# A change to a kernel

A Trainium2 kernel in raw Bass. Each change is traced through the code before it is run; then its result is given, and at the end why.

## The inputs

From the reference program:

~~~python
kernel_name = 'mk_gnn_preln_d2_gnn_r8_5d7da8'
~~~

The reference program's inputs, by name, type and shape:

~~~text
x: float32 [6250, 512]
src: int32 [100000]
dst: int32 [100000]
edge_attr_4: float32 [100000, 4]
edge_attr_8: float32 [100000, 8]
L0_gnn_W0: float32 [512, 512]
L0_gnn_b0: float32 [512]
L0_gnn_lw0: float32 [512, 512]
L0_gnn_lb0: float32 [512]
L0_gnn_g0: float32 [512]
L0_gnn_be0: float32 [512]
L0_gnn_W1: float32 [512, 512]
L0_gnn_b1: float32 [512]
L0_gnn_lw1: float32 [512, 512]
L0_gnn_lb1: float32 [512]
L0_gnn_g1: float32 [512]
L0_gnn_be1: float32 [512]
L0_gnn_pw: float32 [512, 512]
L0_gnn_pb: float32 [512]
L1_gnn_W_up0: float32 [128, 128]
L1_gnn_W_up1: float32 [128, 128]
L1_gnn_W_mlp1: float32 [8, 64]
L1_gnn_W_mlp2: float32 [64, 64]
L1_gnn_W_mlp3: float32 [64, 64]
L1_gnn_W_mlp4: float32 [64, 512]
L1_gnn_W_out0: float32 [256, 128]
L1_gnn_W_out1: float32 [256, 128]
~~~

## The kernel

This version passes the check below. Parts that the changes do not touch are left out, as marked.

~~~python
from contextlib import ExitStack
import concourse.bass as bass
from concourse import mybir
P = 128
N, D, E = 6250, 512, 100000
NW = (N + P - 1) // P
NPAD = NW * P
TAIL = N - (NW - 1) * P
NT = 784
NG = NT // 2
NB = 8
NF = 4
NU = 4
KC = D // P
HID = 64
RB = 8
# ... lines 17 to 23 left out
F16 = mybir.dt.float16
I32 = mybir.dt.int32
X = mybir.AxisListType.X
def build(nc, a, out):
    with ExitStack() as ctx:
        def sb(name, shape, dt=F32):
            return ctx.enter_context(nc.sbuf_tensor(name, shape, dt))
        def sem(name):
# ... lines 32 to 38 stand in the diff
        up_d = dram("up_d", (NPAD, D))
        ext_d = dram("ext_d", (2, NG))
        rng_d = dram("rng_d", (NW, 2), I32)
        bank = [ctx.enter_context(nc.psum_tensor(f"bank{i}", [P, D], F32)) for i in range(8)]
        src_i = sb("src_i", [P, NT], I32)
        dst_f = sb("dst_f", [P, NT])
        y_t = sb("y_t", [P, NT * 4])
        ident = sb("ident", [P, P])
# ... lines 47 to 50 left out
        rdeg = sb("rdeg", [P, NW])
        dinv = sb("dinv", [P, NW])
        dinv2 = sb("dinv2", [P, NW])
        rng = sb("rng", [1, 2 * NW], I32)
# ... lines 55 to 61 stand in the diff
        w1 = sb("w1", [2 * RB, P])
# ... lines 63 to 68 stand in the diff
        ring_h = ring[:, :].bitcast(F16).rearrange("p (b k n) -> p b k n", b=NB, k=2)
        ring_u = ring[:, 0:NU * 2 * D].rearrange("p (b k n) -> p b k n", b=NU, k=2)
        early = [ring[:, i * NT:(i + 1) * NT] for i in range(5)]
        dst_i, hi_i, lo_i = (t.bitcast(I32) for t in early[0:3])
        hi_f, lo_f = early[3:5]
        dst_g = ring[0:NG // 4, 5 * NT:5 * NT + 1024].bitcast(I32)
# ... lines 75 to 85 stand in the diff
        rcol_i = sb("rcol_i", [NW, 2], I32)
        iota_i = sb("iota_i", [P, P], I32)
        pid_i = sb("pid_i", [P, 1], I32)
        pid = sb("pid", [P, 1])
        ef = sb("ef", [2 * RB, 2, D])
# ... lines 91 to 96 stand in the diff
        t32 = sb("t32", [P, 2, D])
        tout = sb("tout", [P, 2, 2 * D], F16)
        st = sb("st", [P, 2, 6])
        mv = sb("mv", [P, 2, 8])
        ohp = sb("ohp", [P, NB, 2, P], F16)
# ... lines 102 to 109 left out
        AT = sb("AT", [P, 8, P])
# ... lines 111 to 113 left out
        xs = sb("xs", [P, D])
        xT = sb("xT", [P, KC, P])
        xw = sb("xw", [P, D])
# ... lines 117 to 124 stand in the diff
        q2 = hB[:, 0, 0:256].rearrange("p (k n) -> p k n", k=2)
        q0 = hB[:, 1, :].rearrange("p (b k n) -> p b k n", b=2, k=2)
        mA, mB, mT = agg, hw, AT
        def s(name):
            return sem(name)
        s_edge, s_small, s_big = s("edges_in"), s("small_weights_in"), s("big_weights_in")
        s_gext, s_extst, s_extld, s_rst, s_rld = (s("ext_ready"), s("ext_stored"), s("ext_loaded"),
                                                  s("ranges_stored"), s("ranges_loaded"))
        s_cst, s_wz, s_wsc, s_rcol = s("constants_ready"), s("weights_zeroed"), s("weights_scaled"), s("ranges_ready")
        ef_in = [s(f"ef_in{i}") for i in range(2)]
# ... lines 135 to 140 stand in the diff
        t_st = [s(f"table0_stored{i}") for i in range(2)]
        n_st1, n_sd1, n_rs1, n_h, n_st2, n_sd2, n_rs2, n_t, n_out = (
            s("norm_stats1"), s("norm_std1"), s("norm_scale1"), s("norm_relu"), s("norm_stats2"),
            s("norm_std2"), s("norm_scale2"), s("norm_table_scaled"), s("norm_table_ready"))
        n_g, n_t32, n_hi = s("norm_times_g"), s("norm_table_f32"), s("norm_table_high")
        def peeled(eng, stages):
            depth = max(d for d, _ in stages)
            for w in range(depth + 1):
                for d, f in stages:
                    if w - d >= 0:
                        f(w - d)
            with eng.Fori(depth + 1, NW) as w:
                for d, f in stages:
                    f(w - d)
            for w in range(NW, NW + depth):
                for d, f in stages:
                    if w - d < NW:
                        f(w - d)
        def after(eng, sm, w, per=1):
            if isinstance(w, int):
                if w > 0:
                    eng.wait_ge(sm, w * per)
            else:
                eng.wait_ge(sm, w * per)
# ... lines 165 to 172 left out
        def window_range(eng, w):
            at = w * 2
# ... lines 175 to 191 left out
            with eng.Fori(2, NW - 1) as w:
                window(w)
            window(NW - 1)
# ... lines 195 to 204 stand in the diff
        G = [gcn_sems(0), gcn_sems(1)]
        w_bank = [[bank[2], bank[3]], [bank[7], bank[5]]]
        m_bank = [bank[4], bank[6]]
        M = {k: s("tp_" + k) for k in (
            "idx_ready", "w_done", "w13", "t2", "q0", "p2", "u_used", "w_read", "onehot", "seg_done",
            "sum_done", "mA", "mB", "turned", "mT_a", "mT_b", "o_done", "x1_in", "out_ready", "stored")}
# ... lines 211 to 213 left out
        def _(sp):
# ... lines 215 to 220 left out
            sp.dma_start(wo[:, 0:2, :], a["W_out0"].rearrange("(c p) n -> p c n", p=P)).then_inc(s_small, 16)
            sp.dma_start(wo[:, 2:4, :], a["W_out1"].rearrange("(c p) n -> p c n", p=P)).then_inc(s_small, 16)
            sp.wait_ge(s_wz, 3)
            for t, k, n in ((w1, "W_mlp1", RB), (w2, "W_mlp2", HID), (w3, "W_mlp3", HID)):
                for h in range(2):
                    sp.dma_start(t[h * n:(h + 1) * n, h * HID:(h + 1) * HID], a[k]).then_inc(s_small, 16)
            for h in range(2):
                for c, f in enumerate((0, 2, 1, 3)):
                    sp.dma_start(w4[h * HID:(h + 1) * HID, c * P:(c + 1) * P],
# ... lines 230 to 243 stand in the diff
                        sp.wait_ge(n_h, j * 2 - 1 + b)
                    sp.dma_start(xin[:, b, :], a["x"][bass.ds((j * 2 + b) * P, P), :]).then_inc(x_in[b], 16)
            def store_table(j):
                for b in range(2):
                    sp.wait_ge(n_out, j * 2 + 1 + b)
                    sp.dma_start(tab_d[0][bass.ds((j * 2 + b) * P, P), :], tout[:, b, :]).then_inc(t_st[b], 16)
# ... lines 250 to 254 left out
            sp.dma_start(xin[0:TAIL, 0, :], a["x"][N - TAIL:N, :]).then_inc(x_in[0], 16)
            store_table(NW // 2 - 1)
            sp.wait_ge(n_out, NW)
            sp.dma_start(tab_d[0][(NW - 1) * P:, :], tout[:, 0, :]).then_inc(t_st[0], 16)
            sp.wait_ge(t_st[0], 16 * (NW // 2 + 1))
            sp.wait_ge(t_st[1], 16 * (NW // 2))
            for L in range(2):
# ... lines 262 to 265 left out
                def store_r(w, S=S):
                    sp.wait_ge(S["relu_done"], w + 1)
                    sp.dma_start(rows(r0_d, w), r[:, :]).then_inc(S["r_stored"], 16)
                def store_tab(w, S=S):
# ... lines 270 to 280 left out
                def store_x1(w, S=S):
                    sp.wait_ge(S["x1_ready"], w + 1)
                    sp.dma_start(rows(x1_d, w), x1[:, :]).then_inc(S["x1_stored"], 16)
                def store_up(w, S=S):
                    sp.wait_ge(S["up_ready"], w + 1)
                    sp.dma_start(rows(up_d, w), uo[:, :]).then_inc(S["up_stored"], 16)
                c = sp.alloc_register(f"sp_gcn{L}_count")
                sp.reg_mov(c, 1)
                def relay(w, S=S, c=c):
                    lo, hi = window_range(sp, w)
                    with sp.Fori(lo, hi) as g:
                        n = sp.snap(c)
                        def arrived(b):
                            sp.wait_ge(S["got"][b], sp.snap((n + (NF - 1)) // NF * 32))
                            sp.nop().then_inc(S["arrived"], 1)
                            sp.reg_add(c, c, 1)
                        pick(sp, sp.snap(n % NF), 0, NF, arrived)
                def load_ef(j):
                    for b in range(2):
                        if not isinstance(j, int) or j > 0:
                            sp.wait_ge(m1, j * 2 - 1 + b)
# ... lines 302 to 320 stand in the diff
                lo, hi = window_range(sp, w)
                with sp.Fori(lo, hi) as g:
                    n = sp.snap(c)
                    def load(b):
                        sp.wait_ge(M["w_done"], n)
                        sp.reg_add(c, c, 1)
                        sp.dma_start(hid[:, b, :], hid_d[bass.ds(g, 1), :, :].rearrange("g p e -> p (g e)")).then_inc(
                            M["hid_in"][b], 16)
                    pick(sp, sp.snap(n % 2), 0, 2, load)
            def load_x1(w):
                after(sp, M["out_ready"], w)
                sp.dma_start(xw[:, :], rows(x1_d, w)).then_inc(M["x1_in"], 16)
            def store_out(w):
                sp.wait_ge(M["out_ready"], w + 1)
                if isinstance(w, int) and w == NW - 1:
                    sp.dma_start(out[N - TAIL:N, :], x1[0:TAIL, :]).then_inc(M["stored"], 16)
                else:
                    sp.dma_start(rows(out, w), x1[:, :]).then_inc(M["stored"], 16)
            peeled(sp, [(0, hidden), (2, store_out), (1, load_x1)])
            sp.wait_ge(M["stored"], 16 * NW)
        @block.gpsimd
        def _(g_):
            g_.iota(iota_i[:, :], [[1, P]], base=0, channel_multiplier=0).then_inc(s_cst, 1)
            g_.iota(pid_i[:, :], [[1, 1]], base=0, channel_multiplier=1).then_inc(s_cst, 1)
            g_.iota(asc_i[:, :], [[1, NG]], base=1, channel_multiplier=0).then_inc(s_cst, 1)
# ... lines 346 to 351 stand in the diff
            def norm_tiles(j, bs):
                for b in bs:
                    g_.wait_ge(n_t, j * 2 + 1 + b)
                    g_.tensor_tensor(tn[:, b, :], tn[:, b, :], bia["g0"][:, :], ALU.mult).then_inc(n_g, 1)
                for b in bs:
                    g_.wait_ge(n_hi, j * 2 + 1 + b)
                    g_.tensor_tensor(tout[:, b, D:], t32[:, b, :], tout[:, b, 0:D], ALU.subtract).then_inc(n_out, 1)
            looped(g_, lambda j: norm_tiles(j, (0, 1)), NW // 2)
            norm_tiles(NW // 2, (0,))
            def gathers(S, table, name, buffers, ring_v, idx_t, idx_by_pool):
# ... lines 362 to 365 left out
                def body(w):
                    lo, hi = window_range(g_, w)
                    with g_.Fori(lo, hi) as g:
                        n = g_.snap(c)
                        if idx_by_pool:
                            g_.wait_ge(S["u_used"], n)
# ... lines 372 to 376 left out
                        def gather(b):
# ... lines 378 to 381 left out
                            for k in range(2):
                                g_.indirect_dma_start(ring_v[:, b, k, :], None, table,
                                                      bass.IndirectOffsetOnAxis(idx_t[:, b, k:k + 1], 0)).then_inc(S["got"][b % len(S["got"])], 16)
                        pick(g_, g_.snap(n % buffers), 0, buffers, gather)
                peeled(g_, [(0, body)])
            g_.wait_ge(s_edge, 64)
            g_.wait_ge(s_rld, 16)
            g_.wait_ge(t_st[0], 16 * (NW // 2 + 1))
            g_.wait_ge(t_st[1], 16 * (NW // 2))
            gathers(G[0], tab_d[0], "gcn0", NB, ring_h, idx, False)
            g_.wait_ge(G[0]["tab_stored"], 16 * NW)
            gathers(G[1], tab_d[1], "gcn1", NB, ring_h, idx, False)
            g_.wait_ge(G[1]["up_stored"], 16 * NW)
            gathers(M, up_d, "tp", NU, ring_u, idx, True)
        @block.scalar
        def _(ac):
            ac.wait_ge(s_small, 16 * (len(bia) + 4 + 6 + 8))
            ac.mul(w1[:, :], w1[:, :], RB ** -0.5)
            for t in (w2, w3):
                ac.mul(t[:, :], t[:, :], SILU_2MOM * HID ** -0.5)
            ac.mul(w4[:, 0:3 * P], w4[:, 0:3 * P], SILU_2MOM * HID ** -0.5)
            ac.mul(w4[:, 3 * P:], w4[:, 3 * P:], SILU_2MOM * HID ** -0.5 * 3 ** -0.5)
            ac.mul(wup[:, :, :], wup[:, :, :], P ** -0.5)
# ... lines 405 to 412 stand in the diff
                    ac.activation(mv[:, b, 2:3], mv[:, b, 1:2], ACT.Sqrt, bias=eps[:, 0:1]).then_inc(n_sd1, 1)
                for b in bs:
                    ac.wait_ge(n_rs1, base + 1 + b)
                    ac.activation(hrel[:, b, :], xin[:, b, :], ACT.Relu, bias=mv[:, b, 4:5],
                                  scale=mv[:, b, 3:4]).then_inc(n_h, 1)
# ... lines 418 to 420 left out
                for b in bs:
                    ac.wait_ge(n_rs2, base + 1 + b)
                    ac.activation(tn[:, b, :], hrel[:, b, :], ACT.Identity, bias=mv[:, b, 4:5],
                                  scale=mv[:, b, 3:4]).then_inc(n_t, 1)
                for b in bs:
                    ac.wait_ge(n_t32, base + 1 + b)
                    after(ac, t_st[b], j, 16)
                    ac.copy(tout[:, b, 0:D], t32[:, b, :]).then_inc(n_hi, 1)
# ... lines 429 to 431 left out
            for L in range(2):
# ... lines 433 to 441 left out
                def copy_at(w, S=S):
# ... lines 443 to 452 left out
                def std(w, S=S):
                    ac.wait_ge(S["stats"], w + 1)
                    ac.activation(mv[:, 0, 2:3], mv[:, 0, 1:2], ACT.Sqrt, bias=eps[:, 0:1]).then_inc(S["std"], 1)
                def scaled(w, S=S):
                    ac.wait_ge(S["scale"], w + 1)
                    ac.activation(tn[:, 0, :], r[:, :], ACT.Identity, bias=mv[:, 0, 4:5],
                                  scale=mv[:, 0, 3:4]).then_inc(S["tn"], 1)
                def high(w, S=S):
# ... lines 461 to 467 left out
                def relu_h(w, S=S):
                    ac.wait_ge(S["scale"], w + 1)
                    after(ac, S["h_turned"], w)
                    ac.activation(hrel[:, 0, :], x1[:, :], ACT.Relu, bias=mv[:, 0, 4:5],
                                  scale=mv[:, 0, 3:4]).then_inc(S["h_ready"], 1)
                def copy_hT(w, S=S):
                    ac.wait_ge(S["h_turned"], w + 1)
                    after(ac, S["up_done"], w)
                    ac.copy(hT[:, :, :], bank[6][:, :].rearrange("p (c n) -> p c n", c=4)).then_inc(S["hT_ready"], 1)
                def up_out(w, S=S):
                    ac.wait_ge(S["up_done"], w + 1)
                    after(ac, S["up_stored"], w, 16)
                    ac.copy(uo[:, :], bank[7][:, :]).then_inc(S["up_ready"], 1)
# ... lines 481 to 486 left out
                def act2(j):
                    for b in range(2):
                        ac.wait_ge(m2, j * 2 + 1 + b)
                        if not isinstance(j, int) or j > 0:
                            ac.wait_ge(m3, j * 2 - 1 + b)
# ... lines 492 to 500 stand in the diff
                else:
                    peeled(ac, [(1, self_high), (2, copy_at), (4, copy_xT), (6, copy_hT), (7, up_out), (3, relu_r), (5, std),
                                (5, relu_h), (0, aggregate)])
# ... lines 504 to 510 stand in the diff
            def weigh(g):
                n = ac.snap(c)
                def pair(u):
                    b = u % 2
                    ac.wait_ge(M["u_used"], n + (NU - 2))
                    ac.copy(yg[:, b, :], y_t[:, bass.ds(g * 8, 8)])
                    ac.drain()
                    ac.wait_ge(M["got"][u], ac.snap((n + (NU - 1)) // NU * 32))
                    for k in range(2):
                        ins = ac.mul(q0[:, b, k, :], ring_u[:, u, k, P:2 * P], yg[:, b, 4 * k + 1:4 * k + 2])
                    ins.then_inc(M["q0"], 1)
                    ac.wait_ge(M["w_done"], n + 2)
                    ac.wait_ge(M["u_used"], n + (NU - 1))
                    for k in range(2):
                        ins = ac.mul(w13[:, k, :], w_bank[k][0][:, 0:2 * P], yg[:, b, 4 * k:4 * k + 1])
                    ins.then_inc(M["w13"], 1)
                    ac.wait_ge(M["t2"], n)
                    ac.wait_ge(M["seg_done"], n)
                    for k in range(2):
                        for m in range(3):
                            ins = ac.mul(msg[:, b, k, 1, P + m * P:2 * P + m * P], t2[:, k, :],
# ... lines 532 to 560 left out
        def _(ve):
            ve.wait_ge(s_edge, 64)
            ve.tensor_scalar(hi_i[:, :], dst_i[:, :], 7, None, ALU.arith_shift_right)
            ve.tensor_scalar(lo_i[:, :], dst_i[:, :], 127, None, ALU.bitwise_and)
            ve.tensor_copy(dst_f[:, :], dst_i[:, :])
            for h in range(2):
                dg = dst_g[:, :].rearrange("p (q e) -> p q e", q=4)
                ve.tensor_reduce(ext[:, h, :], dg, X, ALU.min if h == 0 else ALU.max)
            ve.drain()
# ... lines 570 to 576 stand in the diff
            ve.tensor_copy(wlo[:, :], wlo_i[:, :])
            ve.drain()
            ve.tensor_scalar(ident[:, :], iota[:, :], pid[:, 0:1], None, ALU.is_equal)
            ve.wait_ge(s_small, 16 * (len(bia) + 4 + 6 + 8))
# ... lines 581 to 585 left out
            ve.drain()
            ve.scalar_tensor_tensor(out=rtmp2[:, :], in0=extb[:, 1, :], scalar=wlo[:, 0:1], in1=rtmp[:, :],
                                    op0=ALU.is_ge, op1=ALU.mult)
            ve.drain()
            ve.tensor_reduce(rcol[:, 5:6], rtmp2[:, :], X, ALU.max)
            ve.drain()
            ve.tensor_scalar(rcol[:, 6:7], rcol[:, 5:6], -1.0, float(NG), ALU.mult, ALU.add)
            ve.scalar_tensor_tensor(out=rtmp2[:, :], in0=extb[:, 0, :], scalar=rcol[:, 4:5], in1=asc[:, :],
                                    op0=ALU.is_lt, op1=ALU.mult)
            ve.drain()
            ve.tensor_scalar(rcol[:, 0:1], rcol[:, 6:7], float(NG - 2), None, ALU.min)
            ve.tensor_reduce(rcol[:, 5:6], rtmp2[:, :], X, ALU.max)
            ve.drain()
            ve.scalar_tensor_tensor(out=rcol[:, 1:2], in0=rcol[:, 0:1], scalar=2.0, in1=rcol[:, 5:6],
# ... lines 600 to 621 stand in the diff
                        ve.wait_ge(oh_used, j * 2 - 1 + b)
                    at = bass.ds((j * 2 + b) * 8, 8)
                    ve.tensor_tensor(ohl[:, b, :, :], iota[:, :].unsqueeze(1).broadcast_to([P, 8, P]),
                                     lo_f[:, at].unsqueeze(2).broadcast_to([P, 8, P]), ALU.is_equal)
                    ve.tensor_tensor(ohh[:, b, :, :], iota[:, 0:NW].unsqueeze(1).broadcast_to([P, 8, NW]),
                                     hi_f[:, at].unsqueeze(2).broadcast_to([P, 8, NW]), ALU.is_equal).then_inc(oh_rdy, 1)
# ... lines 628 to 631 left out
            ve.reciprocal(dinv[:, :], rdeg[:, :])
            ve.drain()
            ve.tensor_tensor(dinv2[:, :], dinv[:, :], dinv[:, :], ALU.mult)
            for L in range(2):
                ve.tensor_scalar(dup[:, L, :], dinv[:, :], bound[:, L, 6:7], None, ALU.mult)
                ve.tensor_scalar(dse[:, L, :], dinv[:, :], bound[:, L, 5:6], None, ALU.mult)
# ... lines 638 to 643 stand in the diff
                return ve.bn_aggr(mv[:, b, 0:2], st[:, b, :])
            def scale(b, dcol=None):
                ve.reciprocal(mv[:, b, 3:4], mv[:, b, 2:3])
                ve.drain()
                if dcol is not None:
                    ve.tensor_tensor(mv[:, b, 3:4], mv[:, b, 3:4], dcol, ALU.mult)
                    ve.drain()
                return ve.scalar_tensor_tensor(out=mv[:, b, 4:5], in0=mv[:, b, 0:1], scalar=-1.0, in1=mv[:, b, 3:4],
                                               op0=ALU.mult, op1=ALU.mult)
            def affine(b, dst, g, be, dcol):
                ve.tensor_tensor(tn[:, b, :], tn[:, b, :], g[:, :], ALU.mult)
                ve.drain()
                return ve.scalar_tensor_tensor(out=dst, in0=be[:, :], scalar=dcol, in1=tn[:, b, :],
                                               op0=ALU.mult, op1=ALU.add)
            def norm_tiles(base, j, bs):
                for b in bs:
                    ve.wait_ge(x_in[b], (j + 1) * 16)
                    stats(xin[:, b, :], b).then_inc(n_st1, 1)
# ... lines 662 to 679 left out
            for L in range(2):
# ... lines 681 to 684 left out
                def onehots(w, S=S, c=c):
                    lo, hi = window_range(ve, w)
                    ve.drain()
# ... lines 688 to 697 left out
                    ve.drain()
                    ve.tensor_scalar(iota_w[:, :], iota_w[:, :], float(P), None, ALU.add)
                def self_rows(w, S=S, L=L):
                    ve.wait_ge(S["self_high"], w + 1)
                    after(ve, S["turned"], w)
                    ve.scalar_tensor_tensor(out=hw[:, :], in0=tw[:, D:], scalar=col(rse[:, L, :], w), in1=hw0[:, :],
                                            op0=ALU.mult, op1=ALU.add)
                    ve.drain()
# ... lines 706 to 711 stand in the diff
                    ve.tensor_copy(AT[:, 4:8, :], bank[2][:, :].rearrange("p (c n) -> p c n", c=4)).then_inc(S["at_b"], 1)
                def add_bias(w, S=S, L=L):
                    ve.wait_ge(S["dense_done"], w + 1)
                    after(ve, S["relu_done"], w)
                    ve.tensor_tensor(yb[:, :], bank[3][:, :], bia["b0" if L == 0 else "b1"][:, :],
                                     ALU.add).then_inc(S["y_read"], 1)
                def second_norm(w, S=S):
                    ve.wait_ge(S["relu_done"], w + 1)
                    stats(r[:, :], 0).then_inc(S["stats"], 1)
                    ve.wait_ge(S["std"], w + 1)
                    scale(0, col(dup[:, 1, :], w)).then_inc(S["scale"], 1)
                    ve.wait_ge(S["tn"], w + 1)
                    affine(0, t32[:, 0, :], bia["g1"], bia["be1"], col(dup[:, 1, :], w)).then_inc(S["t32"], 1)
                    ve.wait_ge(S["high"], w + 1)
                    ve.tensor_tensor(tout[:, 0, D:], t32[:, 0, :], tout[:, 0, 0:D], ALU.subtract).then_inc(S["tout"], 1)
                def project_in(w, S=S):
                    ve.wait_ge(S["relu_done"], w + 1)
                    ve.wait_ge(S["r0_in"], (w + 1) * 16)
                    after(ve, S["xs_turned"], w)
                    ve.tensor_tensor(xs[:, :], r[:, :], r0w[:, :], ALU.add).then_inc(S["xs_ready"], 1)
                def residual(w, S=S):
                    ve.wait_ge(S["x_in"], (w + 1) * 16)
                    ve.wait_ge(S["proj_done"], w + 1)
                    after(ve, S["x1_stored"], w, 16)
                    after(ve, S["h_ready"], w)
                    ve.tensor_tensor(x1[:, :], bank[5][:, :], bia["pb"][:, :], ALU.add)
                    ve.drain()
                    ve.tensor_tensor(x1[:, :], x1[:, :], xw[:, :], ALU.add).then_inc(S["x1_ready"], 1)
                    ve.drain()
                    stats(x1[:, :], 0).then_inc(S["stats"], 1)
# ... lines 742 to 748 stand in the diff
            ve.reg_mov(c, 1)
            ve.wait_ge(G[1]["x1_stored"], 16 * NW)
            ve.wait_ge(G[1]["up_ready"], NW)
            ve.nop().then_inc(M["u_used"], NU)
            ve.nop().then_inc(M["w_read"], 1)
            ve.tensor_copy(iota_w[:, :], iota[:, :])
            lo_r, hi_r = ve.alloc_register("dve_tp_lo"), ve.alloc_register("dve_tp_hi")
            def messages(g):
                n = ve.snap(c)
                def pair(ub):
# ... lines 759 to 767 left out
                    ve.drain()
# ... lines 769 to 774 left out
                    for k in range(2):
                        ins = ve.tensor_tensor(t2[:, k, :], w_bank[k][1][:, 0:P], u[:, k, 0:P], ALU.mult)
                    ins.then_inc(M["t2"], 1)
                    ve.drain()
                    for k in range(2):
                        ins = ve.tensor_tensor(msg[:, b, k, 1, 0:P], q2[:, k, :], w_bank[k][1][:, P:2 * P], ALU.mult)
                    ins.then_inc(M["w_read"], 1)
                    ve.wait_ge(M["w13"], n + 1)
                    for k in range(2):
                        ve.tensor_tensor(msg[:, b, k, 0, 0:P], w13[:, k, 0:P], u[:, k, 0:P], ALU.mult)
                        ins = ve.tensor_tensor(msg[:, b, k, 0, P:].rearrange("p (m u) -> p m u", m=3),
# ... lines 786 to 824 left out
            ve.drain()
# ... lines 826 to 829 left out
        def _(pe):
            pe.wait_ge(s_wsc, 1)
            def touch(t, n, start):
                return pe.matmul(t, zeros[:, 0:P], zeros[:, 0:n], start=start, stop=not start, skip_group_check=True)
            def degrees(j, b):
                pe.wait_ge(oh_rdy, j * 2 + 1 + b)
                for t in range(8):
                    ins = pe.matmul(bank[6][:, 0:NW], ohl[:, b, t, :], ohh[:, b, t, :], start=False, stop=False,
                                    skip_group_check=True)
                ins.then_inc(oh_used, 1)
            def histogram(j):
                degrees(j, 0)
                degrees(j, 1)
# ... lines 843 to 849 stand in the diff
                S = G[L]
                WC, WL = (W["W0"], W["lw0"]) if L == 0 else (W["W1"], W["lw1"])
                c = pe.alloc_register(f"pe_gcn{L}_count")
                pe.reg_mov(c, 1)
                pe.nop().then_inc(S["used"], NB)
                pe.nop().then_inc(S["arrived"], NF)
                def edge_sum(w, S=S, c=c):
# ... lines 857 to 859 left out
                    with pe.Fori(lo, hi) as g:
                        n = pe.snap(c)
                        pe.wait_ge(S["arrived"], n + NF)
                        at = pe.snap(n % NB * 2)
                        for k in range(2):
                            for h in range(2):
                                ins = pe.matmul(bank[0][:, :], ohp_k[:, bass.ds(at + k, 1), :].rearrange("p b n -> p (b n)"),
                                                ring_k[:, bass.ds((at + k) * 2 + h, 1), :].rearrange("p b n -> p (b n)"),
                                                start=False, stop=False, skip_group_check=True)
                        ins.then_inc(S["used"], 1)
                        pe.reg_add(c, c, 1)
                    touch(bank[0][:, :], D, False).then_inc(S["sum_done"], 1)
                def turn(w, S=S):
# ... lines 873 to 875 left out
                    for i in range(8):
                        sr = (agg if i < 4 else hw)[:, (i % 4) * P:(i % 4 + 1) * P]
                        ins = pe.transpose(bank[1 + i // 4][:, (i % 4) * P:(i % 4 + 1) * P], sr, ident[:, :])
                    ins.then_inc(S["turned"], 1)
                def dense(w, S=S, WC=WC, WL=WL):
# ... lines 881 to 883 left out
                    for i in range(8):
                        ins = pe.matmul(bank[3][:, :], AT[:, i, :], (WC if i < 4 else WL)[:, i % 4, :],
                                        start=(i == 0), stop=(i == 7))
                    ins.then_inc(S["dense_done"], 1)
                def turn_xs(w, S=S):
                    pe.wait_ge(S["xs_ready"], w + 1)
                    after(pe, S["xT_ready"], w)
                    for i in range(4):
                        ins = pe.transpose(bank[4][:, i * P:(i + 1) * P], xs[:, i * P:(i + 1) * P], ident[:, :])
                    ins.then_inc(S["xs_turned"], 1)
                def project(w, S=S):
                    pe.wait_ge(S["xT_ready"], w + 1)
                    after(pe, S["x1_ready"], w)
                    for i in range(4):
                        ins = pe.matmul(bank[5][:, :], xT[:, i, :], W["pw"][:, i, :], start=(i == 0), stop=(i == 3))
                    ins.then_inc(S["proj_done"], 1)
                def turn_h(w, S=S):
                    pe.wait_ge(S["h_ready"], w + 1)
                    after(pe, S["hT_ready"], w)
                    for i in range(4):
                        sr = hrel[:, 0, 0:P] if i == 0 else hrel[:, 0, P:].rearrange("p (u m) -> p m u", m=3)[:, i - 1, :]
                        ins = pe.transpose(bank[6][:, i * P:(i + 1) * P], sr, ident[:, :])
                    ins.then_inc(S["h_turned"], 1)
                def up(w, S=S):
                    pe.wait_ge(S["hT_ready"], w + 1)
                    after(pe, S["up_ready"], w)
                    for i in range(4):
                        ins = pe.matmul(bank[7][:, i * P:(i + 1) * P], hT[:, i, :], wup[:, min(i, 1), :], start=True, stop=True)
# ... lines 912 to 926 left out
                def layer3(j):
                    for b in range(2):
# ... lines 929 to 931 left out
                        if isinstance(j, int):
                            pe.wait_ge(a1, min(2 * j + 6, NG // 4))
                        else:
                            pe.wait_ge(a1, j * 2 + 6)
                        pe.matmul(bank[4 + b][:, :], w3[:, :], hB[:, b, :], start=True, stop=True).then_inc(m3, 1)
                if L == 0:
                    peeled(pe, [(2, layer2), (0, edge_sum), (1, turn), (3, layer3), (2, dense), (0, layer1),
                                (4, lambda w: None)])
                    pe.wait_ge(a3, NG // 4)
# ... lines 941 to 944 left out
            pe.wait_ge(G[1]["up_ready"], NW)
            pe.wait_ge(G[1]["agg_ready"], NW)
            pe.wait_ge(G[1]["x1_ready"], NW)
            pe.nop().then_inc(M["w_done"], 2)
            pe.nop().then_inc(M["seg_done"], 2)
            def edge_weights(n, b):
                pe.wait_ge(M["hid_in"][b], 16 if isinstance(n, int) else pe.snap((n + 1) // 2 * 16))
                pe.wait_ge(M["w_read"], n)
# ... lines 953 to 960 stand in the diff
                pe.wait_ge(M["p2"], n + 1)
                for k in range(2):
                    for h in range(2):
                        ins = pe.matmul(bank[h][:, :], oh[:, b, k, :], msg[:, b, k, h, :], start=False, stop=False,
                                        skip_group_check=True)
                ins.then_inc(M["seg_done"], 1)
            def turn_m(w):
# ... lines 968 to 972 left out
                for i in range(8):
                    sr = (mA if i < 4 else mB)[:, (i % 4) * P:(i % 4 + 1) * P]
                    ins = pe.transpose(m_bank[i // 4][:, (i % 4) * P:(i % 4 + 1) * P], sr, ident[:, :])
                ins.then_inc(M["turned"], 1)
            def out_product(w):
# ... lines 978 to 980 left out
                for i in range(4):
# ... lines 982 to 984 left out
                    ins = pe.matmul(o, mT[:, second, :], wo[:, 1 if i == 0 else 3, :], start=False, stop=True)
# ... lines 986 to 1049 left out
~~~

## The check

Each version is built for the chip and then run in the instruction-level simulator with its race detector on. The run must end, and the outputs must be finite and agree with the reference within bounds. A version can fail by a data race, a semaphore race, a deadlock, NaN or inf, wrong values, a read of memory that it has not written, or a refusal by the build. The simulator fills memory that was never written with NaN and refuses most reads of bytes that still belong to an earlier tile.

## Change 1, to the kernel above

~~~diff
--- before.py
+++ after.py
@@ -32,7 +32,7 @@
             return ctx.enter_context(nc.semaphore(name))
         def dram(name, shape, dt=F32):
             return nc.dram_tensor(name, shape, dt).ap()
-        hid_d = dram("hid_d", (NG, P, P))
+        hid_d = dram("hid_d", (NG, P, 2 * P), F16)
         tab_d = [dram("tab0_d", (NPAD, 2 * D), F16), dram("tab1_d", (NPAD, 2 * D), F16)]
         r0_d = dram("r0_d", (NPAD, D))
         x1_d = dram("x1_d", (NPAD, D))
@@ -55,7 +55,8 @@
         dup = sb("dup", [P, 2, NW])
         dse = sb("dse", [P, 2, NW])
         rse = sb("rse", [P, 2, NW])
-        bound = sb("bound", [P, 2, 8])
+        bound = sb("bound", [P, 4, 8])
+        peak = sb("peak", [P, 12])
         dense_w = sb("dense_w", [P, 5, KC, D])
         W = {k: dense_w[:, i, :, :] for i, k in enumerate(("W0", "lw0", "W1", "lw1", "pw"))}
         wup = sb("wup", [P, 2, P])
@@ -63,6 +64,8 @@
         w2 = sb("w2", [P, P])
         w3 = sb("w3", [P, P])
         w4 = sb("w4", [P, D])
+        w4h = sb("w4h", [P, D], F16)
+        w4l = sb("w4l", [P, D], F16)
         wo = sb("wo", [P, 4, P])
         bia = {k: sb("v_" + k, [P, D]) for k in ("b0", "lb0", "g0", "be0", "b1", "lb1", "g1", "be1", "pb")}
         ring = sb("ring", [P, NB * 2 * D])
@@ -75,11 +78,6 @@
         ohl = sb("ohl", [P, 2, 8, P], BF16)
         ohh = sb("ohh", [P, 2, 8, NW], BF16)
         ext = sb("ext", [NG // 4, 2, 4])
-        extb = sb("extb", [NW, 2, NG])
-        asc = sb("asc", [NW, NG])
-        asc_i = sb("asc_i", [NW, NG], I32)
-        rtmp = sb("rtmp", [NW, NG])
-        rtmp2 = sb("rtmp2", [NW, NG])
         wlo = sb("wlo", [NW, 1])
         wlo_i = sb("wlo_i", [NW, 1], I32)
         rcol = sb("rcol", [NW, 8])
@@ -91,6 +89,8 @@
         hA = sb("hA", [P, 2, D])
         hB = sb("hB", [P, 2, D])
         hC = sb("hC", [P, 2, D])
+        hH = sb("hH", [P, 2, D], F16)
+        hL = sb("hL", [P, 2, D], F16)
         xin = sb("xin", [P, 2, D])
         hrel = sb("hrel", [P, 2, D])
         tn = sb("tn", [P, 2, D])
@@ -117,8 +117,13 @@
         x1 = sb("x1", [P, D])
         hT = sb("hT", [P, KC, P])
         uo = sb("uo", [P, D])
+        ones, absw, diag = AT[:, 0, :], AT[:, 1:4, :], AT[:, 4:6, :]
+        extb = tout[0:NW, :, :].rearrange("p b n -> p (b n)").bitcast(F32)[:, 0:2 * NG].rearrange("p (a g) -> p a g", a=2)
+        asc, asc_i, rtmp, rtmp2 = (t[0:NW, 0:NG] for t in (xw, x1, uo, xs))
+        asc_i = asc_i.bitcast(I32)
         msg = dense_w[:, 0:2, :, :].rearrange("p a (k h) n -> p a k h n", k=2)
-        hid = hC[:, 0, 0:256].rearrange("p (b n) -> p b n", b=2)
+        hid = hC[:, 0, 0:256].bitcast(F16).rearrange("p (b n) -> p b n", b=2)
+        ef_all = dense_w[:, 1:5, :, :].rearrange("p a c n -> p (a c n)")[:, 0:2 * RB * NG]
         yg = hC[:, 1, 0:16].rearrange("p (b n) -> p b n", b=2)
         w13 = hA[:, 0, :].rearrange("p (k n) -> p k n", k=2)
         t2, q1 = (hA[:, 1, i * 256:(i + 1) * 256].rearrange("p (k n) -> p k n", k=2) for i in range(2))
@@ -135,6 +140,10 @@
         hid_out = [s(f"hid_out{i}") for i in range(2)]
         m1, m2, m3 = s("radial1_sum"), s("radial2_sum"), s("radial3_sum")
         a1, a2, a3 = s("radial1_act"), s("radial2_act"), s("radial3_act")
+        h_hi, h_lo = s("hidden_high"), s("hidden_low")
+        p_ef, p_efm, p_abs, p_diag, p_sum, p_scale, p_w4h = (
+            s("edge_feats_in"), s("edge_feats_peak"), s("radial_abs"), s("peaks_diagonal"), s("peaks_spread"),
+            s("hidden_scales"), s("w4_high"))
         oh_rdy, oh_used = s("degree_onehot_ready"), s("degree_onehot_used")
         deg_sum, deg_ready, deg_sq = s("degree_summed"), s("dinv_ready"), s("degree_root")
         x_in = [s(f"x_in{i}") for i in range(2)]
@@ -195,10 +204,12 @@
         block = ctx.enter_context(nc.Block())
         def gcn_sems(L):
             names = ("used", "onehot", "arrived", "sum_done", "agg_ready", "self_in", "self_high", "self_done",
-                     "turned", "at_a", "at_b", "dense_done", "y_read", "relu_done", "r_stored", "tab_stored",
-                     "stats", "std", "scale", "tn", "t32", "high", "tout", "r0_in", "xs_ready", "xs_turned", "xT_ready",
-                     "proj_done", "x_in", "x1_ready", "x1_stored", "h_ready", "h_turned", "hT_ready", "up_done",
-                     "up_ready", "up_stored")
+                     "turned", "at_a", "at_b", "dense_done", "y_read", "relu_done", "stats", "std", "scale")
+            if L == 0:
+                names += ("r_stored", "tab_stored", "tn", "t32", "high", "tout")
+            else:
+                names += ("r0_in", "xs_ready", "xs_turned", "xT_ready", "proj_done", "x_in", "x1_ready", "x1_stored",
+                          "h_ready", "h_turned", "hT_ready", "up_done", "up_ready", "up_stored")
             S = {k: s(f"gcn{L}_{k}") for k in names}
             S["got"] = [s(f"gcn{L}_gathered{k}") for k in range(NF)]
             return S
@@ -230,14 +241,17 @@
                                  a["W_mlp4"][:, f * P:(f + 1) * P]).then_inc(s_small, 16)
             sp.wait_ge(s_gext, 1)
             sp.dma_start(ext_d.rearrange("a (p q) -> p a q", q=4), ext[:, :, :]).then_inc(s_extst, 16)
-            for k in W:
-                sp.dma_start(W[k][:, :, :], a[k].rearrange("(c p) n -> p c n", p=P)).then_inc(s_big, 16)
+            sp.dma_start(ef_all, a["ef_t"].rearrange("r (q n) -> (r q) n", q=8)).then_inc(p_ef, 16)
+            sp.dma_start(W["W0"][:, :, :], a["W0"].rearrange("(c p) n -> p c n", p=P)).then_inc(s_big, 16)
             sp.wait_ge(s_extst, 16)
             sp.dma_start(extb[:, :, :], ext_d.rearrange("(o a) g -> o a g", o=1).broadcast_to([NW, 2, NG])).then_inc(s_extld, 16)
             sp.wait_ge(s_rcol, 1)
             sp.dma_start(rng_d, rcol_i[:, :]).then_inc(s_rst, 16)
             sp.wait_ge(s_rst, 16)
             sp.dma_start(rng[:, :], rng_d.rearrange("(o w) k -> o (w k)", o=1)).then_inc(s_rld, 16)
+            sp.wait_ge(p_efm, 1)
+            for k in ("lw0", "W1", "lw1", "pw"):
+                sp.dma_start(W[k][:, :, :], a[k].rearrange("(c p) n -> p c n", p=P)).then_inc(s_big, 16)
             def load_x(j):
                 for b in range(2):
                     if not isinstance(j, int) or j > 0:
@@ -302,19 +316,23 @@
                         sp.dma_start(ef[:, b, :], a["ef_t"][:, bass.ds((j * 2 + b) * D, D)]).then_inc(ef_in[b], 16)
                 def store_hid(j):
                     for b in range(2):
-                        sp.wait_ge(a3, j * 2 + 1 + b)
-                        sp.dma_start(hid_d[bass.ds((j * 2 + b) * 4, 4), :, :].rearrange("g p e -> p g e"),
-                                     hC[:, b, :].rearrange("p (g e) -> p g e", g=4)).then_inc(hid_out[b], 16)
+                        sp.wait_ge(h_lo, j * 2 + 1 + b)
+                        for k in range(2):
+                            for i, t in enumerate((hH, hL)):
+                                sp.dma_start(hid_d[bass.ds((j * 2 + b) * 4, 4), i * HID:(i + 1) * HID,
+                                                   k * P:(k + 1) * P].rearrange("g p e -> p g e"),
+                                             t[k * HID:(k + 1) * HID, b, :].rearrange("p (g e) -> p g e", g=4)
+                                             ).then_inc(hid_out[b], 16)
                 if L == 0:
-                    peeled(sp, [(0, relay), (0, load_ef), (0, self_rows), (4, store_hid), (3, store_r), (3, store_tab)])
+                    peeled(sp, [(0, relay), (0, load_ef), (0, self_rows), (5, store_hid), (3, store_r), (3, store_tab)])
                     sp.wait_ge(S["r_stored"], 16 * NW)
                     sp.wait_ge(S["tab_stored"], 16 * NW)
                 else:
                     peeled(sp, [(0, relay), (0, self_rows), (2, load_r0), (5, store_x1), (4, load_x), (7, store_up)])
                     sp.wait_ge(S["x1_stored"], 16 * NW)
                     sp.wait_ge(S["up_stored"], 16 * NW)
-            sp.wait_ge(hid_out[0], 16 * (NG // 8))
-            sp.wait_ge(hid_out[1], 16 * (NG // 8))
+            sp.wait_ge(hid_out[0], 64 * (NG // 8))
+            sp.wait_ge(hid_out[1], 64 * (NG // 8))
             c = sp.alloc_register("sp_tp_count")
             sp.reg_mov(c, 1)
             def hidden(w):
@@ -346,6 +364,7 @@
             g_.iota(wlo_i[:, :], [[1, 1]], base=0, channel_multiplier=P).then_inc(s_cst, 1)
             g_.memset(eps[:, :], EPS).then_inc(s_cst, 1)
             g_.memset(zeros[:, :], 0.0).then_inc(s_cst, 1)
+            g_.memset(ones[:, :], 1.0).then_inc(s_cst, 1)
             g_.memset(w1[:, :], 0.0).then_inc(s_wz, 1)
             g_.memset(w2[:, :], 0.0).then_inc(s_wz, 1)
             g_.memset(w3[:, :], 0.0).then_inc(s_wz, 1)
@@ -405,8 +424,14 @@
             ac.mul(wo[:, :, :], wo[:, :, :], (2 * P) ** -0.5 / AVG)
             ac.drain()
             ac.nop().then_inc(s_wsc, 1)
+            ac.activation(absw[0:2 * RB, 0, :], w1[:, :], ACT.Abs).then_inc(p_abs, 1)
+            ac.activation(absw[:, 1, :], w2[:, :], ACT.Abs).then_inc(p_abs, 1)
+            ac.activation(absw[:, 2, :], w3[:, :], ACT.Abs).then_inc(p_abs, 1)
             ac.wait_ge(deg_ready, 1)
             ac.activation(rdeg[:, :], rdeg[:, :], ACT.Sqrt).then_inc(deg_sq, 1)
+            ac.wait_ge(p_scale, 1)
+            ac.mul(w4h[:, :], w4[:, :], bound[:, 3, 6:7]).then_inc(p_w4h, 1)
+            ac.mul(wo[:, :, :], wo[:, :, :], peak[:, 10:11])
             def norm_tiles(base, j, bs):
                 for b in bs:
                     ac.wait_ge(n_st1, base + 1 + b)
@@ -492,9 +517,14 @@
                         ac.activation(hB[:, b, :], bank[6 + b][:, :], ACT.Silu).then_inc(a2, 1)
                 def act3(j):
                     for b in range(2):
-                        after(ac, hid_out[b], j, 16)
+                        if not isinstance(j, int) or j > 0:
+                            ac.wait_ge(h_lo, j * 2 - 1 + b)
                         ac.wait_ge(m3, j * 2 + 1 + b)
                         ac.activation(hC[:, b, :], bank[4 + b][:, :], ACT.Silu).then_inc(a3, 1)
+                    for b in range(2):
+                        after(ac, hid_out[b], j, 64)
+                        ac.wait_ge(a3, j * 2 + 1 + b)
+                        ac.mul(hH[:, b, :], hC[:, b, :], bound[:, 2, 6:7]).then_inc(h_hi, 1)
                 if L == 0:
                     peeled(ac, [(1, act1), (1, self_high), (2, copy_at), (3, relu_r), (3, std), (3, scaled), (3, high),
                                 (0, aggregate), (2, act2), (3, act3), (4, lambda w: None)])
@@ -504,7 +534,7 @@
             c = ac.alloc_register("act_tp_count")
             ac.reg_mov(c, 1)
             for b in range(2):
-                ac.wait_ge(hid_out[b], 16 * (NG // 8))
+                ac.wait_ge(hid_out[b], 64 * (NG // 8))
             ac.nop().then_inc(M["w13"], 1)
             ac.nop().then_inc(M["p2"], 1)
             lo_r, hi_r = ac.alloc_register("act_tp_lo"), ac.alloc_register("act_tp_hi")
@@ -570,7 +600,7 @@
             ve.nop().then_inc(s_gext, 1)
             ve.tensor_copy(hi_f[:, :], hi_i[:, :])
             ve.tensor_copy(lo_f[:, :], lo_i[:, :])
-            ve.wait_ge(s_cst, 6)
+            ve.wait_ge(s_cst, 7)
             ve.tensor_copy(iota[:, :], iota_i[:, :])
             ve.tensor_copy(pid[:, :], pid_i[:, :])
             ve.tensor_copy(asc[:, :], asc_i[:, :])
@@ -600,22 +630,30 @@
                                     op0=ALU.add, op1=ALU.max)
             ve.drain()
             ve.tensor_copy(rcol_i[:, :], rcol[:, 0:2]).then_inc(s_rcol, 1)
+            def power_of_two(i):
+                ve.drain()
+                ve.tensor_scalar(bound[:, i, 3:4], bound[:, i, 2:3], 1e-30, None, ALU.max)
+                ve.drain()
+                ve.tensor_scalar(bound[:, i, 4:5].bitcast(I32), bound[:, i, 3:4].bitcast(I32), 0x7F800000, None,
+                                 ALU.bitwise_and)
+                ve.drain()
+                ve.tensor_scalar(bound[:, i, 5:6], bound[:, i, 4:5], 2.0 ** -14, None, ALU.mult)
+                ve.drain()
+                ve.reciprocal(bound[:, i, 6:7], bound[:, i, 5:6])
             for L in range(2):
                 for i, k in enumerate((f"g{L}", f"be{L}")):
                     ve.tensor_reduce(bound[:, L, i:i + 1], bia[k][:, :], X, ALU.max, apply_absolute_value=True)
                 ve.drain()
                 ve.scalar_tensor_tensor(out=bound[:, L, 2:3], in0=bound[:, L, 0:1], scalar=22.7, in1=bound[:, L, 1:2],
                                         op0=ALU.mult, op1=ALU.add)
-                ve.drain()
-                ve.tensor_scalar(bound[:, L, 3:4], bound[:, L, 2:3], 1e-30, None, ALU.max)
-                ve.drain()
-                ve.tensor_scalar(bound[:, L, 4:5].bitcast(I32), bound[:, L, 3:4].bitcast(I32), 0x7F800000, None,
-                                 ALU.bitwise_and)
-                ve.drain()
-                ve.tensor_scalar(bound[:, L, 5:6], bound[:, L, 4:5], 2.0 ** -14, None, ALU.mult)
-                ve.drain()
-                ve.reciprocal(bound[:, L, 6:7], bound[:, L, 5:6])
-            ve.drain()
+                power_of_two(L)
+            ve.wait_ge(p_ef, 16)
+            ve.tensor_reduce(peak[:, 0:1], ef_all, X, ALU.max, apply_absolute_value=True).then_inc(p_efm, 1)
+            ve.wait_ge(s_wsc, 1)
+            ve.tensor_reduce(peak[:, 1:2], w4[:, :], X, ALU.max, apply_absolute_value=True)
+            ve.drain()
+            for i in range(2):
+                ve.tensor_scalar(diag[:, i, :], ident[:, :], peak[:, i:i + 1], None, ALU.mult).then_inc(p_diag, 1)
             def degree_onehots(j):
                 for b in range(2):
                     if not isinstance(j, int):
@@ -638,6 +676,24 @@
                 ve.tensor_scalar(rse[:, L, :], rdeg[:, :], bound[:, L, 5:6], None, ALU.mult)
             ve.drain()
             ve.nop().then_inc(deg_ready, 1)
+            ve.wait_ge(p_sum, 1)
+            ve.tensor_reduce(peak[:, 2:4], bank[0][:, 0:2 * P].rearrange("p (i n) -> p i n", i=2), X, ALU.max)
+            ve.tensor_reduce(peak[:, 4:7], bank[1][:, 0:3 * P].rearrange("p (i n) -> p i n", i=3), X, ALU.max)
+            ve.drain()
+            ve.tensor_tensor(peak[:, 7:8], peak[:, 2:3], peak[:, 4:5], ALU.mult)
+            ve.tensor_tensor(peak[:, 8:9], peak[:, 5:6], peak[:, 6:7], ALU.mult)
+            ve.tensor_copy(bound[:, 3, 2:3], peak[:, 3:4])
+            ve.drain()
+            ve.tensor_tensor(bound[:, 2, 2:3], peak[:, 7:8], peak[:, 8:9], ALU.mult)
+            power_of_two(2)
+            power_of_two(3)
+            ve.drain()
+            ve.tensor_tensor(peak[:, 10:11], bound[:, 2, 5:6], bound[:, 3, 5:6], ALU.mult)
+            ve.drain()
+            ve.nop().then_inc(p_scale, 1)
+            ve.wait_ge(p_w4h, 1)
+            ve.scalar_tensor_tensor(out=w4l[:, :], in0=w4[:, :], scalar=bound[:, 3, 6:7], in1=w4h[:, :],
+                                    op0=ALU.mult, op1=ALU.subtract)
             def stats(src, b):
                 ve.bn_stats(st[:, b, :], src)
                 ve.drain()
@@ -706,6 +762,11 @@
                     ve.wait_ge(S["agg_ready"], w + 1)
                     ve.scalar_tensor_tensor(out=agg[:, :], in0=hw[:, :], scalar=col(dinv2, w), in1=agg[:, :],
                                             op0=ALU.mult, op1=ALU.add).then_inc(S["self_done"], 1)
+                def hidden_low(j):
+                    for b in range(2):
+                        ve.wait_ge(h_hi, j * 2 + 1 + b)
+                        ve.scalar_tensor_tensor(out=hL[:, b, :], in0=hC[:, b, :], scalar=bound[:, 2, 6:7],
+                                                in1=hH[:, b, :], op0=ALU.mult, op1=ALU.subtract).then_inc(h_lo, 1)
                 def copy_at(w, S=S):
                     ve.wait_ge(S["turned"], w + 1)
                     after(ve, S["dense_done"], w)
@@ -742,7 +803,8 @@
                     ve.wait_ge(S["std"], w + 1)
                     scale(0).then_inc(S["scale"], 1)
                 if L == 0:
-                    peeled(ve, [(0, onehots), (2, copy_at), (1, self_rows), (3, add_bias), (3, second_norm)])
+                    peeled(ve, [(0, onehots), (4, hidden_low), (2, copy_at), (1, self_rows), (3, add_bias),
+                                (3, second_norm)])
                 else:
                     peeled(ve, [(0, onehots), (2, copy_at), (1, self_rows), (3, add_bias), (3, project_in), (5, residual)])
             c = ve.alloc_register("dve_tp_count")
@@ -843,7 +905,15 @@
             touch(bank[6][:, 0:NW], NW, True)
             looped(pe, histogram, NT // 16)
             touch(bank[6][:, 0:NW], NW, False).then_inc(deg_sum, 1)
+            pe.wait_ge(p_diag, 2)
+            pe.wait_ge(p_abs, 3)
+            for i in range(2):
+                pe.matmul(bank[0][:, i * P:(i + 1) * P], ones[:, :], diag[:, i, :], start=True, stop=True)
+            for i, n in enumerate((2 * RB, P, P)):
+                ins = pe.matmul(bank[1][:, i * P:(i + 1) * P], ones[0:n, :], absw[0:n, i, :], start=True, stop=True)
+            ins.then_inc(p_sum, 1)
             pe.wait_ge(s_big, 16 * len(W))
+            pe.wait_ge(p_scale, 1)
             pe.wait_ge(deg_ready, 1)
             pe.wait_ge(s_rld, 16)
             for L in range(2):
@@ -953,8 +1023,9 @@
                 pe.wait_ge(M["w13"], n)
                 for h in range(2):
                     for k in range(2):
-                        ins = pe.matmul(w_bank[k][h][:, 0:2 * P], hid[k * HID:(k + 1) * HID, b, :],
-                                        w4[k * HID:(k + 1) * HID, h * 2 * P:(h + 1) * 2 * P], start=True, stop=True)
+                        o, at = w_bank[k][h][:, 0:2 * P], slice(h * 2 * P, (h + 1) * 2 * P)
+                        pe.matmul(o, hid[:, b, k * P:(k + 1) * P], w4h[:, at], start=True, stop=False)
+                        ins = pe.matmul(o, hid[:, b, k * P:(k + 1) * P], w4l[:, at], start=False, stop=True)
                 ins.then_inc(M["w_done"], 1)
             def sum_pair(n, b):
                 pe.wait_ge(M["u_used"], n + NU)
~~~

### Trace

1. The diff, in order.
 - `hid_d` becomes (392, 128, 256) F16. `bound` grows to 4 rows. `peak`, `w4h`, `w4l`, `hH`, `hL` are new.
 - `extb`, `asc`, `asc_i`, `rtmp`, `rtmp2` become views of `tout`, `xw`, `x1`, `uo`, `xs`. `ones`, `absw`, `diag` are views of `AT`, and `ef_all` is a view of `dense_w[:, 1:5]`.
 - New semaphores are `h_hi`, `h_lo` and the `p_*` set. The names in `gcn_sems` are split by L.
 - SP loads `ef_all`, delays four weights behind `p_efm`, splits `store_hid` into 4 DMAs, and moves it to depth 5.
 - Pool adds the memset of `ones`. ACT adds the absolute weights, `w4h`, a rescale of `wo`, and a second loop in `act3`.
 - DVE adds the peaks, `w4l`, and `hidden_low` at depth 4. PE adds five matmuls into bank 0 and bank 1, and a two-term product in `edge_weights`.

2. Space. Added per partition: 64 + 48 + 1024 + 1024 + 2048 + 2048 = 6256 bytes. Removed: 3136 + 4*1568 = 9408. The total shrinks.

3. Do the aliases fit? `tout` gives 4096 bytes, or 1024 F32, and `extb` needs 784. `NG` = 392 fits the 512 columns of `xw`, `x1`, `uo`, `xs`. Their own first writers belong to GCN pass 1, long after DVE's range work, and `tout` is first written after DVE's `n_st1` chain. `ef_all` needs 16*392 = 6272 of 8192 columns, and `ef_t` viewed as (16*8) rows has 50176/8 = 6272. `W0` lies in slot 0, outside it. The other four loads follow `sp.wait_ge(p_efm, 1)`.

4. Startup order. `s_cst` receives seven increments and DVE waits for 7. DVE reaches `p_ef`, which SP issues before its own `p_efm` wait. `s_wsc` depends on small weights only. PE finishes its histogram, then needs `p_diag` 2 and `p_abs` 3, both issued before DVE and ACT block on later results. `p_sum` frees DVE, which raises `p_scale`; ACT gives `p_w4h`, and DVE continues. No circle here.

5. Scale arithmetic. `ones` as stationary operand sums over partitions, so each diagonal is spread to all rows and a max gives the global peak. The column sums of |w1|, |w2|, |w3| times the edge peak bound the hidden values, since |silu(x)| <= |x|. `power_of_two` leaves at most 2^15 after scaling, inside F16. `peak[:, 10:11]` undoes both scales in `wo`. PE overwrites bank 0 and bank 1 only after `p_scale`, which follows the DVE reads.

6. Product layout. Rows 0 to 63 of `hid_d[g]` hold the high part and 64 to 127 the low part, with columns k*128 for half k. `w4h` carries W4 in both row halves. The two matmuls give (high + low) times (w4h + w4l). The group is start then stop on one region, back to back. `hid` has 512 F16 elements, matching (2, 256).

7. Buffer reuse. `act3(j)` waits `h_lo` for 2j-1+b before overwriting `hC`: this is exactly `hidden_low(j-1)`, b. `hH` is overwritten after `after(ac, hid_out[b], j, 64)`, and `hL` follows through `h_hi`. No race, but three queues now depend on each other, so the trips need running.

8. Which SP trip meets the ACT wait? In pass 0 ACT runs `act3` at depth 3, so `act3(1)` falls in trip 4. There it waits `hid_out[0]` >= 64, which is `store_hid(0)`. SP has `(5, store_hid)`, so `store_hid(0)` falls in trip 5. Its order is `relay(5)`, `load_ef(5)`, `self_rows(5)`, then the store. ACT trip 4 therefore needs SP trip 5. With the former depth 4, it needed SP trip 4.

9. Can `load_ef(5)` pass? It waits `m1` >= 9+b, which is `layer1(4)`. The bank waits of `layer1` are left out. If it needs `a3` of `act3(1)`, that is raised in the first loop, before the `hid_out` wait. Nothing visible closes a circle here.

10. Can `relay(5)` pass? It may need PE in `edge_sum(5)`, fed by `onehots(5)`, the first item of DVE trip 5. `aggregate(4)` precedes `act3(1)` in ACT trip 4. This can proceed.

11. Can `self_rows(5)` on SP pass? Its lines are left out. It refills the self-row tile for window 5. The reader prints `in0=tw[:, D:]`, with no index by window, so `tw` is one buffer. Safe reuse needs the readers of window 4 to be done: ACT's `self_high(4)`, which by its name and the wait on `S["self_high"]` supplies `hw0`, and DVE's `self_rows(4)`.

12. Where is DVE's `self_rows(4)`? Its depth is 1, so trip 5. The order is `(0, onehots), (4, hidden_low), (2, copy_at), (1, self_rows)`, so `hidden_low(1)` comes first. It waits `h_hi` >= 3, which comes from the second loop of `act3(1)`. ACT stands before that instruction, waiting for `store_hid(0)`.

13. The circle: ACT trip 4 waits `hid_out[0]` >= 64; SP must first get through `self_rows(5)`; that needs DVE `self_rows(4)`; DVE stands in `hidden_low(1)` on `h_hi` >= 3; that increment is behind ACT's wait. ACT's `self_high(4)` is also in trip 5, after the blocked `act3(1)`. Either reader of `tw` closes the circle. All queues issue in program order, so timing cannot free it.

14. Could the start differ? `act3(0)` has no `hid_out` wait, so `h_hi` reaches 2 and `hidden_low(0)` runs in DVE trip 4. SP trip 4 issues no store. The first blocked wait is the one for j = 1.

15. Weighing. Scales, aliases, startup and product layout hold. The depth 5 of `store_hid` against a wait for store j-1 closes a circle through the single `tw`. It rests on one unseen wait, but without that wait the refill would race. The forecast is a hang early in pass 0, around trips 4 and 5, before any output is stored.

Verdict before the run: it deadlocks (chance of passing: 15 in 100).

### Result

The version deadlocked.

~~~text
DeadlockException: Deadlock detected!
simulate(): machine quiescent with 6 timeline(s) still parked — deadlock:
  Core 0: DVE waits for ACT, ACT waits for SP, SP waits for DVE.
  The program has branches, so an instruction said to be still to come may never run.
  Core 0: DVE is stuck at I-5633 (TensorScalarPtr, kernel.py:768): hidden_high (Sem122) is 2 and must be >= 3. ACT I-2968 (Activation, kernel.py:527) would add 1, but comes 1 instruction after I-2967, where ACT is stuck; 9 more instructions would add to it.
  Core 0: ACT is stuck at I-2967 (EventSemaphore, just before kernel.py:527): hid_out0 (Sem114) is 0 and must be >= 64. SP I-669 (DMACopy, kernel.py:322) would add 16, but comes 1 instruction after I-667, where SP is stuck; 27 more instructions would add to it.
  Core 0: SP is stuck at I-667 (DMACopy, kernel.py:279): gcn0_self_done (Sem159) is 4 and must be >= 5. DVE I-5654 (TensorScalarPtr, kernel.py:763) would add 1, but comes 11 instructions after I-5633, where DVE is stuck; 1 more instruction would add to it.
  Core 0: PE is stuck at I-8634 (RegisterAlu, just before kernel.py:948): gcn0_self_done (Sem159) is 4 and must be >= 5. DVE I-5654 (TensorScalarPtr, kernel.py:763) would add 1, but comes 11 instructions after I-5633, where DVE is stuck; 1 more instruction would add to it.
  Core 0: PL is stuck at I-2223 (RegisterAlu): gcn0_onehot (Sem153) is 143 and must be >= 144. DVE I-5612 (TensorTensor, kernel.py:749) adds 1 on each pass of its loop, and DVE is stuck in that loop at I-5633.
~~~

## Trying a fix

Step 13 found this circle: DVE lacks `hidden_high` 3, ACT lacks `hid_out0` 64, and SP's self-row load lacks `gcn0_self_done` 5. The change moved `store_hid` to depth 5. Depth 4 supplies store j-1 in the trip where ACT's `act3(j)` waits for it.

~~~diff
--- before.py
+++ after.py
@@ -325,5 +325,5 @@
                                              ).then_inc(hid_out[b], 16)
                 if L == 0:
-                    peeled(sp, [(0, relay), (0, load_ef), (0, self_rows), (5, store_hid), (3, store_r), (3, store_tab)])
+                    peeled(sp, [(0, relay), (0, load_ef), (0, self_rows), (4, store_hid), (3, store_r), (3, store_tab)])
                     sp.wait_ge(S["r_stored"], 16 * NW)
                     sp.wait_ge(S["tab_stored"], 16 * NW)
~~~

In trip 4, `store_hid(0)` needs `hidden_low(0)`, fed by `act3(0)` of ACT trip 3. SP's `self_rows(4)` needs DVE's `self_rows(3)`, which follows that same `hidden_low(0)`, so no wait points into a later trip. The 64 per store and all buffer waits stay unchanged. The left-out bank waits remain a risk, as do the F16 product and the later phases, which the hang kept from running. Chance of passing: 88 in 100.

The patched version passed the check.

The run confirms that depth 4 cures the fault, and that startup, both passes and the two-term product meet the check; the patched version was not run on a chip. It adds no wait. It gives up only the extra trip of slack that depth 5 left between `hidden_low` and its store. The try's "no wait points into a later trip" was read from printed lines only; the pass shows that the left-out waits close no circle either.

## Why change 1 failed

The rule comes from the code and the message: each queue runs its program in order, so a wait may not need a producer that stands behind it, directly or through other queues.

Before the change, `store_hid` had depth 4, so ACT's wait in trip 4 was met by SP's trip 4, whose `self_rows(4)` needs only `self_rows(3)` of DVE. DVE's queue also held no `hidden_low`, so it had no direct wait for ACT's hidden values, though its `self_rows` did wait for ACT's `self_high`.

A chip would hang too: the Trainium skill's page "Debugging Trainium Hangs" lists unsatisfiable semaphore waits as a cause, and no timing frees this circle.

The trace in hindsight. The forecast was right. Step 8 placed the needed store in SP trip 5, and steps 12 and 13 closed the circle with two of the three thresholds that the message reports. Step 14 says "SP trip 4 issues no store": false as written, since `(3, store_r)` and `(3, store_tab)` put `store_r(1)` and `store_tab(1)` in that trip; only `store_hid` is absent. Steps 11 and 13 rested on left-out lines, inferring the SP wait from the single `tw`; the message settles it as a wait for `gcn0_self_done`. Step 9 left the waits of `layer1` open and step 10 expected `relay(5)` to proceed; the message shows SP past both `relay(5)` and `load_ef(5)`. Step 15 held that scales, aliases, startup and product layout were sound, and the pass of the patched version, which leaves them as they were, agrees.

To carry over. When a stage is added or moved in software-pipelined queues that wait on each other, write for each wait the trip and position of its producer in its own queue, and follow the chain until it ends or returns to the waiting instruction.
